# A change to a kernel

A Trainium2 kernel in raw Bass. Each change is traced through the code before it is run; then its result is given, and at the end why.

## The inputs

From the reference program:

~~~python
kernel_name = 'mk_decoder_postln_d2_seqx_r4_49c775'
~~~

The reference program's inputs, by name, type and shape:

~~~text
x: float32 [16, 128, 256]
ctx_1024: float32 [16, 128, 256]
L0_attn_w1_w: float32 [256, 256]
L0_attn_w1_b: float32 [256]
L0_attn_v1_w: float32 [256, 256]
L0_attn_v1_b: float32 [256]
L0_attn_w2_w: float32 [256, 256]
L0_attn_w2_b: float32 [256]
L0_attn_conv_w: float32 [256, 1, 3]
L0_attn_A: float32 [256, 16]
L0_attn_B_ssm: float32 [256, 16]
L0_attn_C_ssm: float32 [256, 16]
L0_attn_D_ssm: float32 [256]
L0_xattn_Wq: float32 [256, 256]
L0_xattn_Wk: float32 [256, 256]
L0_xattn_Wv: float32 [256, 256]
L0_xattn_Wo: float32 [256, 256]
L0_xattn_bo: float32 [256]
L0_ffn_Wr: float32 [256, 16]
L0_ffn_br: float32 [16]
L0_ffn_W1: float32 [16, 256, 1024]
L0_ffn_b1: float32 [16, 1024]
L0_ffn_W2: float32 [16, 1024, 256]
L0_ffn_b2: float32 [16, 256]
L1_attn_ln1_g: float32 [256]
L1_attn_ln1_b: float32 [256]
L1_attn_Wk: float32 [256, 256]
L1_attn_Wv: float32 [256, 256]
L1_attn_Wr: float32 [256, 256]
L1_attn_Wo: float32 [256, 256]
L1_attn_time_decay: float32 [256]
L1_attn_time_first: float32 [256]
L1_attn_mix_k: float32 [256]
L1_attn_mix_v: float32 [256]
L1_attn_mix_r: float32 [256]
L1_attn_ln2_g: float32 [256]
L1_attn_ln2_b: float32 [256]
L1_attn_Wfk: float32 [256, 1024]
L1_attn_Wfv: float32 [1024, 256]
L1_attn_Wfr: float32 [256, 256]
L1_xattn_gamma_x: float32 [256]
L1_xattn_beta_x: float32 [256]
L1_xattn_gamma_l: float32 [256]
L1_xattn_beta_l: float32 [256]
L1_xattn_Wq: float32 [256, 512]
L1_xattn_Wkv: float32 [256, 1024]
L1_xattn_Wo: float32 [512, 256]
L1_ffn_gate_weight: float32 [32, 256]
L1_ffn_gate_bias: float32 [32]
L1_ffn_w_gate: float32 [32, 256, 128]
L1_ffn_w_up: float32 [32, 256, 128]
L1_ffn_w_down: float32 [32, 128, 256]
L1_ffn_shared_w_gate: float32 [256, 128]
L1_ffn_shared_w_up: float32 [256, 128]
L1_ffn_shared_w_down: float32 [128, 256]
L1_ffn_anchor_w_gate: float32 [16, 256, 64]
L1_ffn_anchor_w_up: float32 [16, 256, 64]
L1_ffn_anchor_w_down: float32 [16, 64, 256]
~~~

## The kernel

This version passes the check below. Parts that the changes do not touch are left out, as marked.

~~~python
from collections import deque
from contextlib import ExitStack
import numpy as np
import concourse.bass as bass
from concourse import mybir
ALU = mybir.AluOpType
ACT = mybir.ActivationFunctionType
AX = mybir.AxisListType
F32 = mybir.dt.float32
F16 = mybir.dt.float16
I32 = mybir.dt.int32
U32 = mybir.dt.uint32
NBT = 16
UNITS = ((0, 4), (4, 4), (8, 3), (11, 2), (13, 2), (15, 1))
ROOMS = (0, 0, 0, 1, 0, 2)
D = 256
EPS = 1e-5
NT0 = 47
NT1 = 127
NTA = 32
ROW0 = 2048 + 2048 + 8
ROW1 = 256 + 256 + 256
ROWX = 258
YS = 128 * (NT1 + NTA)
ROWA = 128 + 128 + 256
PIECES = ((("w1", 256), ("v1", 256), ("w2", 256)),
          (("q0", 256), ("k0", 256), ("v0", 256), ("o0", 256)),
          (("k1", 256), ("v1r", 256), ("r1", 256), ("o1", 256), ("fr", 256), ("fk", 1024)),
          (("q2", 512), ("kv2", 1024)),
          (("r0", 16), ("sg", 128), ("su", 128), ("gw", 32)))
WCOLS = {}
WIDTH = []
for _i, _piece in enumerate(PIECES):
    _at = 0
    for _n, _w in _piece:
        WCOLS[_n] = (_i, _at, _w)
        _at += _w
    WIDTH.append(_at)
VEC = ["w1_b", "v1_b", "cw0", "cw1", "cw2", "Dss", "g1", "b1", "td", "tf", "mk", "mv", "mr", "g2", "b2",
       "gx", "bx", "gl", "bl"]
CST = {}
_at = 0
# ... lines 43 to 46 left out
NC = _at
ROWS = ["w2_b", "bo", "br", "gb"]
class Engine:
    def __init__(self, sem, chained):
        self.q, self.sem, self.n, self.seen, self.chained = [], sem, 0, {}, chained
    def wait(self, *handles):
        for sem, value in handles:
            if self.seen.get(id(sem), 0) < value:
                self.seen[id(sem)] = value
                self.q.append((sem, value))
    def __call__(self, fn, *a, w=(), sig=True, free=False, **kw):
        self.wait(*w)
        if self.chained and self.n and not free:
            self.wait((self.sem, self.n))
        if sig:
            self.n += 1
            self.q.append((fn, a, kw, self.sem, 1))
        else:
            self.q.append((fn, a, kw, None, 0))
        return (self.sem, self.n)
    def dma(self, fn, out, in_, lane, w=(), **kw):
        self.wait(*w)
        if lane.n:
            self.wait((lane.sem, lane.n))
        lane.n += 16
        self.q.append((fn, (out, in_), kw, lane.sem, 16))
        return (lane.sem, lane.n)
    def gather(self, fn, out, src, idx, lane, w=()):
        self.wait(*w)
        if lane.n:
            self.wait((lane.sem, lane.n))
        lane.n += 16
        self.q.append((fn, (out, None, src, bass.IndirectOffsetOnAxis(ap=idx, axis=0)), {}, lane.sem, 16))
        return (lane.sem, lane.n)
    def scatter(self, fn, dst, idx, src, lane, w=()):
        self.wait(*w)
        if lane.n:
            self.wait((lane.sem, lane.n))
        lane.n += 16
        self.q.append((fn, (dst, bass.IndirectOffsetOnAxis(ap=idx, axis=0), src, None), {}, lane.sem, 16))
        return (lane.sem, lane.n)
    def dma_at(self, index, most, size, out, src, lane, w=()):
        self.wait(*w)
        if lane.n:
            self.wait((lane.sem, lane.n))
        lane.n += 16
        def run(eng):
            at = eng.value_load(index, min_val=0, max_val=most)
            eng.dma_start(out, src[bass.ds(at * size, size), :]).then_inc(lane.sem, 16)
        self.q.append((run,))
        return (lane.sem, lane.n)
    def copy_at(self, index, most, size, out, src, w=()):
        self.wait(*w)
        self.n += 1
        def run(eng):
            at = eng.value_load(index, min_val=0, max_val=most)
            eng.tensor_copy(out, src[:, bass.ds(at * size, size)]).then_inc(self.sem, 1)
        self.q.append((run,))
        return (self.sem, self.n)
    def emit(self, eng):
        for item in self.q:
            if len(item) == 1:
                item[0](eng)
            elif len(item) == 2:
                eng.wait_ge(item[0], item[1])
            else:
                fn, a, kw, sem, n = item
                ins = fn(*a, **kw)
                if n:
                    ins.then_inc(sem, n)
class Lane:
    def __init__(self, sem):
        self.sem, self.n = sem, 0
class Slots:
    def __init__(self, items):
        self.q = deque((i, ()) for i in items)
    def get(self):
        return self.q.popleft()
    def put(self, item, *handles):
        self.q.append((item, handles))
def pipeline(items, every=1):
    live, items, n = [], deque(items), 0
    while items or live:
        if items and n % every == 0:
            live.append(items.popleft())
        live = [g for g in live if next(g, "end") != "end"]
        n += 1
def build(nc, ins, out):
    with ExitStack() as ctx:
        nsem = [0]
        def sem():
            nsem[0] += 1
            return ctx.enter_context(nc.semaphore(f"s{nsem[0]}"))
        T = Engine(sem(), False)
        V = Engine(sem(), True)
        A = Engine(sem(), False)
        G = Engine(sem(), True)
        S = Engine(sem(), False)
        v, a, p, t, s = nc.vector, nc.scalar, nc.gpsimd, nc.tensor, nc.sync
        arena = ctx.enter_context(nc.sbuf_tensor("arena", [128, 53200], F32))
        top, limit = [0], [53200]
        banks = [ctx.enter_context(nc.psum_tensor(f"bank{i}", [128, 512], F32)) for i in range(8)]
        def alloc(n):
            at = top[0]
            top[0] += (n + 15) // 16 * 16
            assert top[0] <= limit[0], top[0]
            return arena[:, at:at + n]
        def view(ap, off, dims, p0=0, p1=128):
            base = ap[p0:p1, off:off + 1]
            return bass.AP(tensor=base.tensor, offset=base.offset, ap=[list(base.ap[0])] + [list(d) for d in dims])
        def barrier():
            marks = [(e.sem, e.n) for e in (T, V, A, G)]
            for e in (T, V, A, G, S):
                e.wait(*marks)
        def mm(o, l, r, start, stop, w=(), sig=False):
            return T(t.matmul, o, l, r, start=start, stop=stop, w=w, sig=sig, skip_group_check=True)
        def tr(o, i, idn, w=(), sig=False):
            return T(t.transpose, o, i, idn, w=w, sig=sig)
        def sbc(e, n):
            return e[:, n:n + 1]
        X = alloc(16 * D)
        XT = alloc(2 * 2048)
        vec = alloc(2 * len(VEC))
        cst = alloc(NC)
        rows = alloc(D * len(ROWS))
        abc = alloc(96)
        wo2_at = top[0]
        wo2 = alloc(4 * D)
        wfv = alloc(8 * D)
        wsd = alloc(D)
        b2r = alloc(D)
        stats = Slots([alloc(48) for _ in range(6)])
        W, marks = [None] * 5, [0] * 6
        for i in (4, 3, 2, 1, 0):
            marks[i + 1] = top[0]
            W[i] = alloc(2 * WIDTH[i])
        marks[0] = top[0]
        def wcol(name, kc, c0=0, n=None):
            i, at, width = WCOLS[name]
            n = width if n is None else n
            return W[i][:, kc * WIDTH[i] + at + c0:kc * WIDTH[i] + at + c0 + n]
        def vcol(name, kc):
            i = 2 * VEC.index(name) + kc
            return vec[:, i:i + 1]
        def cc(name, i=0, n=None):
            at, width = CST[name]
            return cst[:, at + i:at + i + (width - i if n is None else n)]
        def row(name, dims, n=0):
            return view(rows, D * ROWS.index(name) + n, dims)
        ident = cc("ident")
        xv = ins["x"].rearrange("(g b t) f -> g t b f", g=4, b=4)
        cv = ins["ctx"].rearrange("(g b t) f -> g t b f", g=4, b=4)
        def load_w(i):
            return S.dma(s.dma_start, view(W[i], 0, [[WIDTH[i], 2], [1, WIDTH[i]]]), ins[f"w{i}"].rearrange("(k p) n -> p k n", p=128), Lane(sem()))
        h_abc = S.dma(s.dma_start, abc[:, 0:96], ins["abc"], Lane(sem()))
        h_vec = S.dma(s.dma_start, vec[:, 0:2 * len(VEC)], ins["vec"], Lane(sem()))
        h_cst = S.dma(s.dma_start, cst, ins["cst"], Lane(sem()))
        h_x, h_w = [], [None] * 5
        for g in range(4):
            h_x.append(S.dma(s.dma_start, view(X, g * 1024, [[256, 4], [1, 256]]), xv[g], Lane(sem())))
            if g == 0:
                h_w[0] = load_w(0)
        h_rows = S.dma(s.dma_start, rows, ins["rows"], Lane(sem()))
        for e in (T, V, A, G):
            e.wait(h_cst)
        ps = Slots(range(8))
        def bank(i):
            return banks[i][:, :]
# ... lines 215 to 231 left out
        def to_feature(src, w, nb=4, nk=2):
            got = []
            for kc in range(nk):
                bk, bw = ps.get()
                T.wait(*w, *bw)
                for b in range(nb):
                    h = tr(bank(bk)[:, b * 128:(b + 1) * 128], src(b, kc), ident, sig=(b == nb - 1))
                got.append((kc, bk, h))
            return got
        top[0] = marks[0]
        P = alloc(4096)
        tmpA = alloc(32)
        K = alloc(2 * 256)
# ... lines 245 to 250 left out
        kd = nc.dram_tensor("kd", [256, 256], F32, kind="Internal").ap()
# ... lines 252 to 276 left out
        def load_toeplitz(q):
            tb, tw = mP.get()
            src = bass.AP(tensor=kd.tensor, offset=q * 16 * 256, ap=[[1, 128], [256, 16], [1, 128]])
            return tb, S.dma(s.dma_start, view(tb, 0, [[128, 16], [1, 128]]), src, lanes[q % 5], w=[h_kd, *tw])
        toeplitz = deque(load_toeplitz(q) for q in range(5))
        def phase_a(g):
# ... lines 283 to 331 left out
            yield
        pipeline([phase_a(g) for g in range(4)])
        T.wait(*h_xc.values(), h_pad)
        ssm_h = []
        turned = cy
        def state_space(q):
# ... lines 338 to 359 left out
            yield
        pipeline([state_space(q) for q in range(16)])
        for i in (1, 4, 2):
            h_w[i] = load_w(i)
        h_late = [S.dma(s.dma_start, view(wo2, 0, [[256, 4], [1, 256]]), ins["wo2"].rearrange("(k p) n -> p k n", p=128), Lane(sem())),
                  S.dma(s.dma_start, view(wfv, 0, [[256, 8], [1, 256]]), ins["wfv"].rearrange("(k p) n -> p k n", p=128), Lane(sem())),
                  S.dma(s.dma_start, wsd, ins["wsd"], Lane(sem())),
                  S.dma(s.dma_start, b2r[0:16, :], ins["b2"], Lane(sem()))]
        h_w[3] = load_w(3)
        zt = Slots([P[:, i * 1024:(i + 1) * 1024] for i in range(2)])
        h_x1 = {}
        def phase_b(g):
# ... lines 372 to 388 left out
                ps.put(bk, hv)
            zt.put(z, h)
            yield
            h_x1[g] = yield from layernorm(lambda b: X[:, g * 1024 + b * 256:g * 1024 + b * 256 + 256], lambda b: X[:, g * 1024 + b * 256:g * 1024 + b * 256 + 256], 4)
            yield
        pipeline([phase_b(g) for g in range(4)])
        barrier()
        top[0] = 50912
        mx, posi0, held = alloc(128), alloc(32), alloc(2048)
        yg = Slots([held[:, i * 256:(i + 1) * 256] for i in range(8)])
        lg, pr, mi, idf, sm1 = (held[:, at:at + n] for at, n in ((0, 256), (256, 256), (512, 128), (640, 32), (672, 64)))
        OH = held[:, 736:992].bitcast(F16)
        xd0 = nc.dram_tensor("xd0", [2048, 256], F32, kind="Internal").ap()
        h_xd = []
        top[0], limit[0] = marks[1], 50912
        none = alloc(1462)
        V(v.memset, none, 0.0, free=True)
        xs1 = nc.dram_tensor("xs1", [(32 * 17 + 1) * 128, ROWX], F32, kind="Internal").ap()
        xsa = nc.dram_tensor("xsa", [(16 * 17 + 1) * 128, ROWX], F32, kind="Internal").ap()
        ys1 = nc.dram_tensor("ys1", [YS + 7 * 2048, 256], F32, kind="Internal").ap()
        fills = deque([(xsa, 2176 * e, 2176) for e in range(16)] + [(xs1, 2176 * e, 2176) for e in range(32)] + [(xsa, 16 * 2176, 128), (xs1, 32 * 2176, 128)])
        fl = [Lane(sem()) for _ in range(3)]
        h_fill = []
        def fill_zeros(src, width, w):
            if fills:
                dst, at, n = fills.popleft()
                k = n // 128 * ROWX // width
                to = bass.AP(tensor=dst.tensor, offset=at * ROWX, ap=[[k * width, 128], [width, k], [1, width]])
                h_fill.append(S.dma(s.dma_start, to, view(src, 0, [[0, k], [1, width]]), fl[len(h_fill) % 3], w=[w]))
        ctxb = Slots([alloc(1024) for _ in range(2)])
        cT = Slots([alloc(1024) for _ in range(2)])
        qm = Slots([alloc(2048) for _ in range(2)])
        kT = Slots([alloc(1024) for _ in range(2)])
        Vb = Slots([alloc(4 * 512) for _ in range(2)])
        oT = Slots([alloc(1024) for _ in range(2)])
        pe = Slots([alloc(512) for _ in range(8)])
        mq = Slots([alloc(128) for _ in range(3)])
        mT = Slots([alloc(128) for _ in range(2)])
        rc = Slots([alloc(256) for _ in range(2)])
        sel = alloc(576)
        h_sel = S.dma(s.dma_start, sel, ins["sel"], Lane(sem()))
        clane = [Lane(sem()) for _ in range(2)]
        for i in range(2):
            vb, _ = Vb.get()
# ... lines 433 to 438 left out
        def softmax_block(bk, h, nh, nk, m, mo):
            V(v.tensor_reduce, m[:, mo:mo + nh], view(bank(bk), 0, [[nk, nh], [1, nk]]), AX.X, ALU.max, w=[h], free=True)
            b1, bw = sb.get()
            h = V(v.tensor_tensor, view(b1, 0, [[nk, nh], [1, nk]]), view(bank(bk), 0, [[nk, nh], [1, nk]]), view(m, mo, [[1, nh], [0, nk]]), ALU.subtract, w=bw)
            ps.put(bk, h)
            yield
            h = A(a.activation, b1, b1, ACT.Exp, w=[h])
            return b1, h
        def turn_block(b1, h):
            bk, bw = ps.get()
            T.wait(h, *bw)
            for j in range(4):
                h = tr(bank(bk)[:, j * 128:(j + 1) * 128], b1[:, j * 128:(j + 1) * 128], ident, sig=(j == 3))
            sb.put(b1, h)
            b2, bw = pt.get()
            h = A(a.activation, b2, bank(bk), ACT.Copy, w=[h, *bw])
            ps.put(bk, h)
            return b2, h
        C = [dict() for _ in range(4)]
        def xrow(g):
            return lambda b: X[:, (4 * g + b) * 256:(4 * g + b) * 256 + 256]
        def load_c(g):
            cb, cw = ctxb.get()
            C[g]["ctx"] = cb, S.dma(s.dma_start, view(cb, 0, [[256, 4], [1, 256]]), cv[g], clane[g % 2], w=cw)
        def pre_c(g):
            c = C[g]
# ... lines 465 to 513 left out
        def parts(g, b):
            q, k = C[g]["q"], C[g]["k"]
            keys = [[k[32 * r:32 * r + 32, m * 512 + b * 128:m * 512 + b * 128 + 128] for r in range(4)] for m in range(2)]
            ques = [[q[32 * r:32 * r + 32, j * 512 + b * 128:j * 512 + b * 128 + 128] for r in range(4)] for j in range(4)]
            return keys, ques
        def four():
            got = [ps.get() for _ in range(4)]
            for _, bw in got:
                T.wait(*bw)
            return [i for i, _ in got]
# ... lines 524 to 538 left out
        def turned_max(m, hm):
            bk, bw = ps.get()
            h = tr(bank(bk)[:, 0:128], m, ident, w=[hm, *bw], sig=True)
            mq.put(m, h)
            mt, w = mT.get()
            hm = A(a.activation, mt, bank(bk)[:, 0:128], ACT.Copy, w=[h, *w])
            ps.put(bk, hm)
            return mt, hm
# ... lines 547 to 592 left out
        def logits(c0, nb, name, E, hx):
            for kc, bk, h in to_feature(lambda b, kc: X[:, (c0 + b) * 256 + kc * 128:(c0 + b) * 256 + kc * 128 + 128], [hx], nb):
                h = A(a.activation, XT[:, kc * 2048 + c0 * 128:kc * 2048 + (c0 + nb) * 128], bank(bk)[:, 0:128 * nb], ACT.Copy, w=[h])
                ps.put(bk, h)
            yield
            bk, bw = ps.get()
            T.wait(h, *bw)
            for b in range(nb):
                c = c0 + b
                for kc in range(2):
                    h = mm(bank(bk)[:, b * E:b * E + E], XT[:, kc * 2048 + c * 128:kc * 2048 + c * 128 + 128], wcol(name, kc), kc == 0, kc == 1, sig=(b == nb - 1 and kc == 1))
            return bk, h
        def choose_c(g):
            h_xd.append(S.dma(s.dma_start, xd0[512 * g:512 * g + 512, :].rearrange("(c p) f -> p c f", p=128), view(X, g * 1024, [[256, 4], [1, 256]]), Lane(sem()), w=[h_x1[g]]))
            T.wait(h_w[4])
            bk, h = yield from logits(4 * g, 4, "r0", 16, h_x1[g])
            l3, p3 = view(lg, 64 * g, [[16, 4], [1, 16]]), view(pr, 64 * g, [[16, 4], [1, 16]])
            h = V(v.tensor_tensor, l3, view(bank(bk), 0, [[16, 4], [1, 16]]), row("br", [[0, 4], [1, 16]]), ALU.add, w=[h, h_rows])
# ... lines 611 to 620 left out
            for fn, d in ((v.max, None), (v.max_index, mi.bitcast(U32))):
                for c in range(4 * g, 4 * g + 4):
                    if d is None:
                        V(fn, mx[:, 8 * c:8 * c + 8], pr[:, 16 * c:16 * c + 16], free=c > 4 * g)
                    else:
                        V(fn, d[:, 8 * c:8 * c + 8], mx[:, 8 * c:8 * c + 8], pr[:, 16 * c:16 * c + 16], free=c > 4 * g)
            V(v.tensor_copy, view(idf, 8 * g, [[2, 4], [1, 2]]), view(mi.bitcast(U32), 32 * g, [[8, 4], [1, 2]]))
            C[g]["oh"] = V(v.tensor_tensor, view(OH, 128 * g, [[16, 8], [1, 16]]), view(idf, 8 * g, [[1, 8], [0, 16]]), view(cc("iota"), 0, [[0, 8], [1, 16]]), ALU.is_equal)
        def post_c(g):
# ... lines 630 to 632 left out
            for b2 in range(2):
# ... lines 634 to 643 left out
                yield
            h_x1[g] = yield from layernorm(xrow(g), xrow(g), 4)
            yield
            yield from choose_c(g)
            yield
        def nothing():
            yield
        for g in range(2):
            load_c(g)
        for _ in pre_c(0):
            pass
        pre, post, es, slot = None, None, None, [0]
        def fill():
            if post:
                next(post, None)
            if pre and slot[0] % 3 != 2:
                next(pre, None)
            slot[0] += 1
        for n in range(16):
            g, b = n // 4, n % 4
            if b == 0:
                for _ in pre or ():
                    pass
                pre, slot[0] = (pre_c(g + 1) if g < 3 else None), 0
            m, hm = maxima(g, b)
            if n:
                values((n - 1) // 4, (n - 1) % 4, es)
            fill()
            if n and b == 0:
                for _ in post or ():
                    pass
                post = post_c(g - 1)
            for _ in range(1 + n % 2):
                fill_zeros(none, 1462, hm)
            mt, hm = turned_max(m, hm)
            fill()
            es = powers(g, b, mt, hm)
            fill()
        values(3, 3, es)
        for _ in post:
            pass
        for _ in post_c(3):
            pass
        barrier()
        top[0] = marks[2]
        tri16 = alloc(64).bitcast(F16)
        ones16 = alloc(64).bitcast(F16)
        def route(E, KK, NT, OH, oh_h, keep, spare, big, o):
            for n, sz in (("posi", 16 * KK), ("exp", NT), ("gidx", NT)):
                o[n] = o[n] if n in o else keep(sz)
            first = spare(48 * E)
            o["ex"], o["cs"], o["t16"] = (first[:, i * 16 * E:(i + 1) * 16 * E] for i in range(3))
            for n, sz in (("ti", E), ("te", E),
                          ("pos", 16 * KK), ("hl", 16 * KK), ("cmp", NT), ("iok", 64 * KK)):
                o[n] = spare(sz)
            iok = o["iok"].bitcast(F16)
            V(v.tensor_copy, tri16, cc("tri"))
            V(v.tensor_copy, ones16, cc("ones"), free=True)
            hm = V(v.tensor_copy, view(iok, 0, [[KK, 128], [1, KK]]), view(cc("iota"), 0, [[1, 128], [0, KK]]), free=True)
            b1, w1 = ps.get()
            b2, w2 = ps.get()
            T.wait(hm, oh_h, *w1, *w2)
            for lhs, bk in ((ones16, b2), (tri16, b1)):
                for kk in range(KK):
                    h = mm(bank(bk)[:, 0:16 * E], lhs, view(OH, kk * E, [[KK * E, 16], [1, E]]), kk == 0, kk == KK - 1, sig=True)
                if bk == b2:
                    h2 = h
            yield
            ec = [[16, E], [1, 16]]
            V(v.tensor_copy, view(o["cs"], 0, ec), view(bank(b2), 0, [[1, E], [E, 16]]), w=[h2])
# ... lines 714 to 718 left out
            V(v.tensor_reduce, o["ti"], view(o["t16"], 0, ec), AX.X, ALU.add)
            h1 = V(v.tensor_tensor_scan, o["te"], cc("ones", 0, E), o["ti"], 0.0, ALU.mult, ALU.add)
            yield
            b3, w3 = ps.get()
            h3 = tr(bank(b3)[0:E, 0:128], o["te"], ident, w=[h1, *w3], sig=True)
            V(v.tensor_tensor, o["ti"], o["te"], o["ti"], ALU.subtract)
            ex3 = view(o["ex"], 0, [[1, 16], [16, E]])
            V(v.scalar_tensor_tensor, ex3, view(o["ti"], 0, [[0, 16], [1, E]]), 128.0, ex3, ALU.mult, ALU.add)
            hb = V(v.tensor_tensor, ex3, view(bank(b1), 0, [[E, 16], [1, E]]), ex3, ALU.add, w=[h])
            ps.put(b1, hb)
            ps.put(b2, hb)
            h3 = V(v.tensor_scalar, o["cmp"][0:E, :], cc("iota", 0, NT)[0:E, :], bank(b3)[0:E, 0:1], None, ALU.is_ge, w=[h3])
            h3 = mm(bank(b3)[:, 128:128 + NT], cc("ones")[0:E, :], o["cmp"][0:E, :], True, True, w=[h3], sig=True)
            yield
            V(v.tensor_tensor, view(big, 0, [[KK * E, 16], [E, KK], [1, E]]), view(OH, 0, [[KK * E, 16], [E, KK], [1, E]]), view(o["ex"], 0, [[1, 16], [0, KK], [16, E]]), ALU.mult)
            yield
            V(v.tensor_reduce, o["pos"], view(big, 0, [[E, 16 * KK], [1, E]]), AX.X, ALU.add)
            yield
            pi, ti, hl = o["posi"].bitcast(I32), o["pos"].bitcast(I32), o["hl"].bitcast(F16)
            n = 16 * KK
            V(v.tensor_copy, pi, o["pos"])
            V(v.tensor_scalar, ti, pi, 7, None, ALU.logical_shift_right)
            V(v.tensor_copy, hl[:, 0:n], ti)
            V(v.tensor_scalar, ti, pi, 127, None, ALU.bitwise_and)
            V(v.tensor_copy, hl[:, n:2 * n], ti)
            o["hexp"] = V(v.tensor_scalar, o["exp"].bitcast(I32), bank(b3)[:, 128:128 + NT], float(E - 1), None, ALU.min, w=[h3])
            ps.put(b3, o["hexp"])
            yield
            n_in = min(3, 48 * E // (128 * KK))
            bufs = Slots([first[:, i * 128 * KK:(i + 1) * 128 * KK] for i in range(n_in)] + [spare(128 * KK) for _ in range(3 - n_in)])
            bk, bw = ps.get()
            T.wait(*bw)
            todo = None
            def products(c, b, lo, hi, h, h0):
                T.wait(h, h0)
                for kk in range(KK):
                    h = mm(bank(bk)[:, 0:NT], view(lo, kk, [[KK, 128]]), view(hi, kk, [[KK, NT]]), c == 0 and kk == 0, c == 15 and kk == KK - 1, sig=True)
                bufs.put(b, h)
                return h
            for c in range(16):
                if todo:
                    products(*todo)
                b, w = bufs.get()
                lo, hi = b.bitcast(F16)[:, 0:128 * KK], b.bitcast(F16)[:, 128 * KK:(128 + NT) * KK]
                h = V(v.tensor_tensor, view(hi, 0, [[KK, NT], [1, KK]]), view(iok, 0, [[KK, NT], [1, KK]]), view(hl, c * KK, [[0, NT], [1, KK]]), ALU.is_equal, w=w, free=c > 0)
                h0 = V(v.tensor_tensor, view(lo, 0, [[KK, 128], [1, KK]]), view(iok, 0, [[KK, 128], [1, KK]]), view(hl, n + c * KK, [[0, 128], [1, KK]]), ALU.is_equal, free=True)
                h = A(a.activation, hi, hi, ACT.Copy, scale=cc("tok", c, 1), w=[h])
                todo = (c, b, lo, hi, h, h0)
                yield
            h = products(*todo)
            o["h"] = V(v.tensor_copy, o["gidx"].bitcast(I32), bank(bk)[:, 0:NT], w=[h], free=True)
            ps.put(bk, o["h"])
            yield
        ys0 = nc.dram_tensor("ys0", [NT0 * 128, 256], F32, kind="Internal").ap()
        Gm = alloc(256)
        GT = XT[:, 0:2048]
        h = C[3]["oh"]
        r = {"posi": posi0}
        r["big"] = alloc(512)
        for _ in route(16, 2, NT0, OH, h, alloc, alloc, r["big"], r):
            pass
        V(v.tensor_tensor, view(r["big"], 0, [[32, 16], [16, 2], [1, 16]]), view(OH, 0, [[32, 16], [16, 2], [1, 16]]), view(mx, 0, [[8, 16], [1, 2], [0, 16]]), ALU.mult)
        hg = V(v.tensor_reduce, Gm.rearrange("p (c e) -> p c e", c=16), view(r["big"], 0, [[32, 16], [1, 16], [16, 2]]), AX.X, ALU.add)
        for g in range(4):
            bk, bw = ps.get()
            T.wait(hg, *bw)
            for b in range(4):
                h = tr(bank(bk)[0:16, b * 128:(b + 1) * 128], Gm[:, (4 * g + b) * 16:(4 * g + b) * 16 + 16], ident, sig=(b == 3))
            h_gt = V(v.tensor_copy, GT[0:16, g * 512:(g + 1) * 512], bank(bk)[0:16, :], w=[h], free=True)
            ps.put(bk, h_gt)
        wring = Slots([alloc(ROW0) for _ in range(5)])
        xring = Slots([alloc(256) for _ in range(5)])
        xtr = Slots([alloc(256) for _ in range(2)])
        hr = Slots([XT[:, 2048:3072], XT[:, 3072:4096], alloc(1024)])
        yr = Slots([alloc(256) for _ in range(3)])
        wl = [Lane(sem()) for _ in range(8)]
        xl = [Lane(sem()) for _ in range(8)]
        yl = [Lane(sem()) for _ in range(3)]
        G.wait(r["h"], *h_xd)
        S.wait(r["hexp"])
        exps, gidx = r["exp"].bitcast(I32), r["gidx"].bitcast(I32)
        wbank = ins["bank0"]
        h_ys, first = [], []
        def tile0(i):
            wt, ww = wring.get()
            hw = S.dma_at(exps[0:1, i:i + 1], 15, 128, wt, wbank, wl[i % 5], w=[*ww, *first[i - 1:i]])
            xt_, xw = xring.get()
            hx = G.gather(p.indirect_dma_start, xt_, xd0, gidx[:, i:i + 1], xl[i % 5], w=xw)
            if i < 4:
                first.append(hx)
            yield
            yield
            bk, bw = ps.get()
            T.wait(hx, *bw)
            for j in range(2):
                h = tr(bank(bk)[:, j * 128:(j + 1) * 128], xt_[:, j * 128:(j + 1) * 128], ident, sig=(j == 1))
            xring.put(xt_, h)
            xt2, xw = xtr.get()
            h = V(v.tensor_copy, xt2, bank(bk)[:, 0:256], w=[h, *xw], free=True)
            ps.put(bk, h)
            yield
            T.wait(h, hw)
            hb, hbw = hr.get()
            for mg in range(2):
                bk, bw = ps.get()
                T.wait(*bw)
                hs = []
                for m in range(4):
                    mm_ = 4 * mg + m
                    for j in range(2):
                        h = mm(bank(bk)[:, m * 128:(m + 1) * 128], wt[:, 1024 * j + 128 * mm_:1024 * j + 128 * mm_ + 128], xt2[:, j * 128:(j + 1) * 128], j == 0, j == 1, sig=(m == 3 and j == 1))
                for m in range(4):
                    mm_ = 4 * mg + m
                    o_, i_ = hb[:, mm_ * 128:(mm_ + 1) * 128], bank(bk)[:, m * 128:(m + 1) * 128]
                    if mg:
                        hh = V(v.tensor_scalar, o_, i_, sbc(wt, 4096 + mm_), 0.0, ALU.add, ALU.max, w=[h, *hbw], free=True)
                    else:
                        hh = A(a.activation, o_, i_, ACT.Relu, bias=sbc(wt, 4096 + mm_), w=[h, *hbw])
                if mg:
                    h1 = hh
                else:
                    h0 = hh
                ps.put(bk, hh)
            xtr.put(xt2, h)
            yield
            yield
            bk, bw = ps.get()
            T.wait(h0, h1, *bw)
            for m in range(8):
                h = mm(bank(bk)[:, 0:256], hb[:, m * 128:(m + 1) * 128], wt[:, 2048 + m * 256:2048 + m * 256 + 256], m == 0, m == 7, sig=(m == 7))
            wring.put(wt, h)
            hr.put(hb, h)
            yb, yw = yr.get()
            h = A(a.activation, yb, bank(bk)[:, 0:256], ACT.Copy, w=[h, *yw])
            ps.put(bk, h)
            h = S.dma(s.dma_start, ys0[i * 128:(i + 1) * 128, :], yb, yl[i % 3], w=[h])
            yr.put(yb, h)
            h_ys.append(h)
            yield
        pipeline([tile0(i) for i in range(NT0)])
        for e in (T, V, A, G):
            e.wait(*h_ys[-3:])
        G.wait(*h_ys)
        barrier()
        cl = [Lane(sem()) for _ in range(8)]
        posi = posi0.bitcast(I32)
        def comb0(g):
            got = {}
            for b in range(4):
                c = 4 * g + b
                for kk in range(2):
                    buf, w = yg.get()
                    got[b, kk] = (buf, G.gather(p.indirect_dma_start, buf, ys0, posi[:, 2 * c + kk:2 * c + kk + 1], cl[2 * b + kk], w=w))
                if b == 1:
                    yield
            yield
            hx = []
            for b2 in range(2):
                bk, bw = ps.get()
                T.wait(h_gt, *bw, *h_late)
                for b in range(2):
                    c = 4 * g + 2 * b2 + b
                    h = mm(bank(bk)[:, b * 256:(b + 1) * 256], GT[0:16, c * 128:(c + 1) * 128], b2r[0:16, :], True, True, sig=(b == 1))
                xx = X[:, g * 1024 + b2 * 512:g * 1024 + b2 * 512 + 512]
# ... lines 883 to 891 left out
            yield
            yield from layernorm(xrow(g), xrow(g), 4)
        top[0] = marks[2]
        dec = alloc(1024)
        sm2 = alloc(32)
        xnb = Slots([alloc(1024) for _ in range(2)])
        XN = Slots([alloc(2 * 516) for _ in range(2)])
# ... lines 899 to 906 left out
        XI = Slots([alloc(1024) for _ in range(2)])
        kk_ = Slots([alloc(4096)])
        rl = Slots([alloc(512) for _ in range(3)])
        th = Slots([alloc(512) for _ in range(2)])
        none = alloc(ROWX)
        V(v.memset, none, 0.0, free=True)
        tdc = [vec[:, 2 * VEC.index("td"):2 * VEC.index("td") + 2]]
        h = A(a.activation, sm2[:, 0:2], tdc[0], ACT.Exp)
# ... lines 915 to 919 left out
        for _ in range(2):
# ... lines 921 to 923 left out
        def affine(src, hs, gn, bn):
            xn, xw = XN.get()
            for kc, bk, h in to_feature(src, [hs]):
                hn = V(v.tensor_scalar, view(xn, 516 * kc + 1, [[129, 4], [1, 128]]), view(bank(bk), 0, [[128, 4], [1, 128]]), vcol(gn, kc), vcol(bn, kc), ALU.mult, ALU.add, w=[h, *xw], free=True)
                ps.put(bk, hn)
            return xn, hn, h
        def phase_e(g):
            xg = lambda b: X[:, (4 * g + b) * 256:(4 * g + b) * 256 + 256]
            yield from comb0(g)
            xb, xw = xnb.get()
            h = yield from layernorm(xg, lambda b: xb[:, b * 256:(b + 1) * 256], 4, w=xw)
            fill_zeros(none, ROWX, (V.sem, V.n))
            yield
            fill_zeros(none, ROWX, (T.sem, T.n))
            xn, hn, h = affine(lambda b, kc: xb[:, b * 256 + kc * 128:b * 256 + kc * 128 + 128], h, "g1", "b1")
            xnb.put(xb, h)
            mixed = []
# ... lines 941 to 1070 left out
        pipeline([phase_e(g) for g in range(4)], every=2)
# ... lines 1072 to 1074 left out
        XB = Slots([alloc(6 * ROWX) for _ in range(2)])
        wd = alloc(224)
        h_wd = S.dma(s.dma_start, wd, ins["wd"], Lane(sem()))
        def chooser(nb):
            got = [alloc(n * nb) for n in (32, 32, 32, 4, 16, 16, 4, 8, 8, 6)] + [alloc(96 * nb).bitcast(F16), alloc(8 * nb).bitcast(F16)]
            return got + [alloc(192 * nb), alloc(32), alloc(nb), alloc(32 * nb), alloc(16 * nb), alloc(7 * nb)]
# ... lines 1081 to 1095 left out
        LT = Slots([alloc(2048) for _ in range(2)])
# ... lines 1097 to 1106 left out
        F = [dict() for _ in range(4)]
        FB = [dict() for _ in range(16)]
# ... lines 1109 to 1186 left out
        def half_f(g, b, hf):
# ... lines 1188 to 1222 left out
            for e, hn in es:
                bk, bw = ps.get()
                T.wait(hn, *bw)
                for i in range(4):
                    h = tr(bank(bk)[:, i * 128:(i + 1) * 128], e[:, i * 128:(i + 1) * 128], ident, sig=(i == 3))
# ... lines 1228 to 1332 left out
        def place(c0, nb, hx, hp, ht):
# ... lines 1334 to 1339 left out
            hc = A(a.activation, view(b, 256, [[ROWX, nb], [1, 2]]), view(wd, 14 * c0 + 12, [[14, nb], [1, 2]]), ACT.Copy, w=[h_wd])
            hs = [G.scatter(p.indirect_dma_start, xsa, at[:, 6 * nb + c:6 * nb + c + 1], b[:, ROWX * c:ROWX * c + ROWX], sl[c], w=[hc, hp]) for c in range(nb)]
            h_sa.extend(hs)
            XB.put(b, *hs)
            yield
            for c in range(nb):
# ... lines 1346 to 1349 left out
                for kk in range(6):
                    hs.append(G.scatter(p.indirect_dma_start, xs1, at[:, 6 * c + kk:6 * c + kk + 1], b[:, ROWX * kk:ROWX * kk + ROWX], sl[kk], w=[hc, hp]))
                    if kk % 2:
                        yield
# ... lines 1354 to 1371 left out
        def post_f(g, b):
# ... lines 1373 to 1382 left out
            yield
            h = yield from layernorm(lambda _b: xg, lambda _b: xg, 1)
            yield
            for u, (c0, nb) in enumerate(UNITS):
                if c0 + nb == 4 * g + b + 1:
                    yield from choose_f(u, c0, nb, h)
                    yield
        items = [pre_f(0)] + [nothing() for _ in range(7)] + [keys_f(0, 0)] + [nothing() for _ in range(6)]
        last = None
        for g in range(4):
            for b in range(4):
                blocks = [half_f(g, b, 0), half_f(g, b, 1)]
                n = 4 * g + b + 1
                blocks.insert(0, keys_f(n // 4, n % 4) if n < 16 else nothing())
                blocks.insert(2, post_f(*last) if last else nothing())
                if b == 0 and g < 3:
                    blocks.insert(2, pre_f(g + 1))
                items += blocks
                last = (g, b)
        WB = arena[:, marks[4]:marks[4] + 32 * ROW1]
        h_wb, r1 = [], {}
        def load_experts():
            i = len(h_wb)
            h_wb.append(S.dma(s.dma_start, view(WB, 4 * i * ROW1, [[ROW1, 4], [1, ROW1]]), ins["bank1"][512 * i:512 * (i + 1), :].rearrange("(e p) n -> p e n", p=128), Lane(sem()), w=[r1["h"]] if i >= 4 else ()))
        def early():
            yield
            S.wait((T.sem, T.n), (V.sem, V.n), (A.sem, A.n), (G.sem, G.n))
            for i in range(4):
                load_experts()
        pipeline(items + [nothing() for _ in range(3)] + [early(), post_f(*last)] + [nothing() for _ in range(5)] + [shared(g) for g in range(4)])
        for _ in placing[-1]:
            pass
        barrier()
        limit[0] = 45216
        top[0] = marks[4] + 32 * ROW1
        old = arena[:, wo2_at:wo2_at + 3072]
        aring = Slots([old[:, i * ROWA:(i + 1) * ROWA] for i in range(6)] + [spare])
        yr = Slots([alloc(256) for _ in range(4)])
        xring = Slots([alloc(ROWX) for _ in range(6)])
        wbufs = [alloc(ROW1) for _ in range(3)]
        aring.put(wbufs[2][:, 0:ROWA])
        xt4 = Slots(range(2))
        xtr = Slots([rooms[0][12][:, i * 256:(i + 1) * 256] for i in range(3)])
        hr = Slots([rooms[0][0], rooms[0][1]])
        twd = alloc(2 * (NTA + NT1))
        def tables(E, NT, run, o):
            cnt, t16, ti, te = alloc(E), sh1[:, 0:16 * E], alloc(E), alloc(E)
            o["exp"], o["blk"] = alloc(NT), alloc(NT)
            V(v.scalar_tensor_tensor, cnt, cc("iota", 0, E), -2176.0, run, ALU.mult, ALU.add)
            V(v.tensor_tensor, view(t16, 0, [[16, E], [1, 16]]), view(cnt, 0, [[1, E], [0, 16]]), view(cc("iota128"), 0, [[0, E], [1, 16]]), ALU.is_gt)
            V(v.tensor_reduce, ti, view(t16, 0, [[16, E], [1, 16]]), AX.X, ALU.add)
            h = V(v.tensor_tensor_scan, te, cc("ones", 0, E), ti, 0.0, ALU.mult, ALU.add)
            yield
            bk, bw = ps.get()
            T.wait(h, *bw)
            tr(bank(bk)[0:E, 0:128], te, ident)
            h = tr(bank(bk)[0:E, 128:256], ti, ident, sig=True)
            tT, cmp_ = sh2[0:E, 0:256], sh2[0:E, 256:256 + NT]
            h = V(v.tensor_copy, tT, bank(bk)[0:E, 0:256], w=[h])
            ps.put(bk, h)
            h = V(v.tensor_scalar, cmp_, cc("iota", 0, NT)[0:E, :], tT[:, 0:1], None, ALU.is_ge)
            yield
            bk, bw = ps.get()
            T.wait(h, *bw)
            mm(bank(bk)[:, 0:NT], cc("ones")[0:E, :], cmp_, True, True)
            h = mm(bank(bk)[:, 128:128 + NT], tT[:, 128:256], cmp_, True, True, sig=True)
            j = sh3[:, 0:NT]
            V(v.tensor_tensor, j, cc("iota", 0, NT), bank(bk)[:, 128:128 + NT], ALU.subtract, w=[h])
            V(v.tensor_scalar, o["exp"].bitcast(I32), bank(bk)[:, 0:NT], float(E - 1), None, ALU.min, free=True)
            h = V(v.scalar_tensor_tensor, j, bank(bk)[:, 0:NT], 17.0, j, ALU.mult, ALU.add)
            ps.put(bk, h)
            o["h"] = V(v.tensor_scalar, o["blk"].bitcast(I32), j, 17.0 * E, None, ALU.min)
            yield
        sh1, sh2, sh3 = (WB[:, 24576 - 512 * (i + 1):24576 - 512 * i] for i in range(3))
        ra = {}
        h_y = []
        xl1, yl1 = [Lane(sem()) for _ in range(6)], [Lane(sem()) for _ in range(4)]
        def scale_row(n, xt_, hx):
            tw = twd[:, 2 * n:2 * n + 2]
            V(v.tensor_copy, tw[:, 0:1], xt_[:, 256:257], w=[hx], free=True)
            return tw, V(v.scalar_tensor_tensor, tw.bitcast(I32)[:, 1:2], cc("part"), 128.0 * n, xt_[:, 257:258], ALU.add, ALU.max, free=True)
        def send(n, tw, yb, h, hd):
            h = G.scatter(p.indirect_dma_start, ys1, tw.bitcast(I32)[:, 1:2], yb, yl1[n % 4], w=[h, hd])
            yr.put(yb, h)
            h_y.append(h)
        def anchors(i):
            exps, blks = ra["exp"].bitcast(I32), ra["blk"].bitcast(I32)
            two = (2 * i, 2 * i + 1)
            xs = []
            for n in two:
                xt_, xw = xring.get()
                xs.append((xt_, S.dma_at(blks[0:1, n:n + 1], 17 * 16, 128, xt_[:, 0:ROWX], xsa, xl1[n % 6], w=[ra["h"], *xw])))
            yield
            ws = []
            for n in two:
                wt, ww = aring.get()
                E = S if n % 4 == 3 else A
                ws.append((wt, E.dma_at(exps[0:1, n:n + 1], 15, 128, wt[:, 0:ROWA], ins["banka"], wl[n % 8], w=[ra["h"], *ww])))
            if i % 2 and len(h_wb) < 8:
                load_experts()
            yield
# ... lines 1484 to 1489 left out
            tws = []
            for n, (xt_, hx) in zip(two, xs):
                tws.append(scale_row(n, xt_, hx))
                xring.put(xt_, h, tws[-1][1])
# ... lines 1494 to 1518 left out
            for k, n in enumerate(two):
                tw, hd = tws[k]
                yb, yw = yr.get()
                if k:
                    h = V(v.tensor_scalar, yb, bank(got[k][0])[:, 0:256], tw[:, 0:1], None, ALU.mult, w=[hs[k], hd, *yw], free=True)
                else:
                    h = A(a.activation, yb, bank(got[k][0])[:, 0:256], ACT.Copy, scale=tw[:, 0:1], w=[hs[k], hd, *yw])
                ps.put(got[k][0], h)
                send(n, tw, yb, h, hd)
            yield
        def tile1(i, n):
            exps, blks = r1["exp"].bitcast(I32), r1["blk"].bitcast(I32)
            xt_, xw = xring.get()
            hx = S.dma_at(blks[0:1, i:i + 1], 17 * 32, 128, xt_[:, 0:ROWX], xs1, xl1[n % 6], w=[r1["h"], *xw])
            yield
            yield
            bk, bw = ps.get()
            T.wait(hx, *bw)
            for j in range(2):
                h = tr(bank(bk)[:, j * 128:(j + 1) * 128], xt_[:, j * 128:(j + 1) * 128], ident, sig=(j == 1))
            tw, hd = scale_row(n, xt_, hx)
            xring.put(xt_, h, hd)
            xt2, xw = xtr.get()
            h = A(a.activation, xt2, bank(bk)[:, 0:256], ACT.Copy, w=[h, *xw])
            ps.put(bk, h)
            yield
            wt, ww = wring.get()
            hw = V.copy_at(exps[0:1, i:i + 1], 31, ROW1, wt, WB, w=[*ww, *h_wb])
            yield
            bk, bw = ps.get()
            T.wait(h, hw, *bw)
            for u in range(2):
                for j in range(2):
                    h = mm(bank(bk)[:, u * 128:(u + 1) * 128], wt[:, (2 * u + j) * 128:(2 * u + j) * 128 + 128], xt2[:, j * 128:(j + 1) * 128], j == 0, j == 1, sig=(u == 1 and j == 1))
            xtr.put(xt2, h)
            hb, hbw = hr.get()
            h = A(a.activation, hb, bank(bk)[:, 0:128], ACT.Silu, w=[h, *hbw])
            yield
            h = V(v.tensor_tensor, hb, bank(bk)[:, 128:256], hb, ALU.mult, w=[h], free=True)
            ps.put(bk, h)
            yield
            bk, bw = ps.get()
            h = mm(bank(bk)[:, 0:256], hb, wt[:, 512:768], True, True, w=[h, *bw], sig=True)
            wring.put(wt, h)
            hr.put(hb, h)
            yb, yw = yr.get()
            h = A(a.activation, yb, bank(bk)[:, 0:256], ACT.Copy, scale=tw[:, 0:1], w=[h, hd, *yw])
            ps.put(bk, h)
            send(n, tw, yb, h, hd)
            yield
        for _ in tables(16, NTA, runa, ra):
            pass
        S.wait(*h_sa)
        items = [tables(32, NT1, run1, r1)]
        pipeline(items + [anchors(i) for i in range(NTA // 2)])
        assert len(h_sh) == 4 and len(h_wb) == 8
        S.wait(*h_s1)
        V.wait(r1["h"])
        wring = Slots([])
        for _ in range(2):
            n4, w = xt4.get()
            wring.put(wbufs[n4], *w)
        wring.put(wbufs[2], *[h for _, w in aring.q for h in w])
        for b, w in (XB.get(), XB.get()):
            for i in range(2):
                wring.put(b[:, i * ROW1:(i + 1) * ROW1], *w)
        pipeline([tile1(i, NTA + i) for i in range(NT1)])
        S.wait(*h_y)
        S.wait((V.sem, V.n))
        yg = Slots([WB[:, i * 1792:(i + 1) * 1792] for i in range(6)])
        acc = Slots([xtr.get()[0] for i in range(3)])
        cl = [Lane(sem()) for _ in range(6)]
        ol = [Lane(sem()) for _ in range(3)]
        h_out = []
        def comb1(c):
            b, w = yg.get()
            hb = S.dma(s.dma_start, b, ys1[YS + 896 * c:YS + 896 * (c + 1), :].rearrange("(p k) f -> p (k f)", k=7), cl[c % 6], w=w)
            yield
            yield
            yield
            yield
            xx = X[:, c * 256:(c + 1) * 256]
            ht = G(p.tensor_tensor, b[:, 1536:1792], b[:, 1280:1536], b[:, 1536:1792], ALU.add, w=[hb])
            bk, bw = ps.get()
            T.wait(hb, h_sh[c // 4], *h_late, *bw)
            mm(bank(bk)[:, 0:256], ident, xx, True, False)
            mm(bank(bk)[:, 0:256], XT[:, c * 128:(c + 1) * 128], wsd, False, False)
            for kk in range(5):
# ... lines 1607 to 1611 left out
            ac, aw = acc.get()
            h = yield from layernorm(lambda b: xx, lambda b: ac, 1, w=[hx, *aw])
            h = S.dma(s.dma_start, out[c * 128:(c + 1) * 128, :], ac, ol[c % 3], w=[h])
            acc.put(ac, h)
            h_out.append(h)
            yield
        pipeline([comb1(c) for c in range(16)])
        S.wait(*h_out)
        block = ctx.enter_context(nc.Block())
        @block.sync
        def _(e):
            S.emit(e)
        @block.tensor
        def _(e):
            T.emit(e)
        @block.vector
        def _(e):
            V.emit(e)
        @block.scalar
        def _(e):
            A.emit(e)
        @block.gpsimd
        def _(e):
            G.emit(e)
def constants():
    c = np.zeros((128, NC), np.float32)
    def put(name, val):
        at, w = CST[name]
        c[:, at:at + w] = val
    r = np.arange(128)
    put("ident", np.eye(128))
# ... lines 1643 to 1658 left out
def destinations():
    r = np.arange(128)
    wd = np.zeros((128, 16, 7, 2), np.float32)
    wd[:, :, 6, 0] = 0.1
    wd[:, :, :, 1] = YS + 896 * np.arange(16)[None, :, None] + 7 * r[:, None, None] + np.arange(7)[None, None, :]
    return wd.reshape(128, 224)
def selectors():
    r = np.arange(128)
    lines = (r[:, None] % 32 == np.arange(4)[None, :])[:, :, None].repeat(128, 2).reshape(128, 512)
    halves = np.broadcast_to(np.arange(32)[None, :] < 16, (128, 32))
    return np.concatenate([lines, halves, ~halves], 1).astype(np.float32)
def kernel(**inputs):
    import concourse.bacc as bacc
    from concourse.bass_utils import run_bass_kernel_spmd as run
    I = {k: np.asarray(x) for k, x in inputs.items()}
    cat = lambda xs: np.ascontiguousarray(np.concatenate(xs, 1))
# ... lines 1675 to 1703 left out
    ins = {k: nc.dram_tensor(f"in_{k}", x.shape, mybir.dt.from_np(x.dtype), kind="ExternalInput").ap() for k, x in arrays.items()}
    out = nc.dram_tensor("out_x", (2048, 256), F32, kind="ExternalOutput").ap()
# ... lines 1706 to 1709 left out
~~~

## The check

Each version is built for the chip and then run in the instruction-level simulator with its race detector on. The run must end, and the outputs must be finite and agree with the reference within bounds. A version can fail by a data race, a semaphore race, a deadlock, NaN or inf, wrong values, a read of memory that it has not written, or a refusal by the build. The simulator fills memory that was never written with NaN and refuses most reads of bytes that still belong to an earlier tile.

## Change 1, to the kernel above

~~~diff
--- before.py
+++ after.py
@@ -1,5 +1,5 @@
 from collections import deque
-from contextlib import ExitStack
+from contextlib import ExitStack, contextmanager
 import numpy as np
 import concourse.bass as bass
 from concourse import mybir
@@ -18,6 +18,8 @@
 NT0 = 47
 NT1 = 127
 NTA = 32
+LIKELY0 = 41
+LIKELY1 = 114
 ROW0 = 2048 + 2048 + 8
 ROW1 = 256 + 256 + 256
 ROWX = 258
@@ -103,12 +105,22 @@
             eng.tensor_copy(out, src[:, bass.ds(at * size, size)]).then_inc(self.sem, 1)
         self.q.append((run,))
         return (self.sem, self.n)
-    def emit(self, eng):
-        for item in self.q:
+    def emit(self, eng, q=None):
+        for item in self.q if q is None else q:
             if len(item) == 1:
                 item[0](eng)
             elif len(item) == 2:
                 eng.wait_ge(item[0], item[1])
+            elif len(item) == 6:
+                count, least, most, body, had, gets = item
+                at = eng.value_load(count, min_val=0, max_val=most)
+                with eng.If(at > least):
+                    self.emit(eng, body)
+                with eng.Else():
+                    if gets:
+                        if had:
+                            eng.wait_ge(self.sem, had)
+                        eng.sem_inc(self.sem, gets)
             else:
                 fn, a, kw, sem, n = item
                 ins = fn(*a, **kw)
@@ -162,6 +174,18 @@
             return T(t.matmul, o, l, r, start=start, stop=stop, w=w, sig=sig, skip_group_check=True)
         def tr(o, i, idn, w=(), sig=False):
             return T(t.transpose, o, i, idn, w=w, sig=sig)
+        @contextmanager
+        def where_more(count, least, most, h):
+            engines = (T, V, A, G, S)
+            outer = []
+            for e in engines:
+                e.wait(h)
+                outer.append((e.q, e.n, dict(e.seen)))
+                e.q = []
+            yield
+            for e, (q, n, seen) in zip(engines, outer):
+                q.append((count, least, most, e.q, n, e.n - n))
+                e.q, e.seen = q, seen
         def sbc(e, n):
             return e[:, n:n + 1]
         X = alloc(16 * D)
@@ -689,7 +713,7 @@
         tri16 = alloc(64).bitcast(F16)
         ones16 = alloc(64).bitcast(F16)
         def route(E, KK, NT, OH, oh_h, keep, spare, big, o):
-            for n, sz in (("posi", 16 * KK), ("exp", NT), ("gidx", NT)):
+            for n, sz in (("posi", 16 * KK), ("exp", NT), ("gidx", NT), ("n", 1)):
                 o[n] = o[n] if n in o else keep(sz)
             first = spare(48 * E)
             o["ex"], o["cs"], o["t16"] = (first[:, i * 16 * E:(i + 1) * 16 * E] for i in range(3))
@@ -766,6 +790,7 @@
                 todo = (c, b, lo, hi, h, h0)
                 yield
             h = products(*todo)
+            o["hn"] = V(v.tensor_copy, o["n"].bitcast(I32), o["te"][:, E - 1:E])
             o["h"] = V(v.tensor_copy, o["gidx"].bitcast(I32), bank(bk)[:, 0:NT], w=[h], free=True)
             ps.put(bk, o["h"])
             yield
@@ -855,7 +880,15 @@
             yr.put(yb, h)
             h_ys.append(h)
             yield
-        pipeline([tile0(i) for i in range(NT0)])
+        pipeline([tile0(i) for i in range(LIKELY0)])
+        with where_more(r["n"].bitcast(I32)[0:1, 0:1], LIKELY0, NT0, r["hn"]):
+            kept = wl
+            wl, xl, yl = ([Lane(sem()) for _ in range(n)] for n in (5, 5, 3))
+            pipeline([tile0(i) for i in range(LIKELY0, NT0)])
+            V.wait(*h_ys[LIKELY0:])
+            V(v.memset, r["exp"][:, 0:1], 0.0)
+        wl = kept
+        del h_ys[LIKELY0:]
         for e in (T, V, A, G):
             e.wait(*h_ys[-3:])
         G.wait(*h_ys)
@@ -1427,11 +1460,12 @@
         twd = alloc(2 * (NTA + NT1))
         def tables(E, NT, run, o):
             cnt, t16, ti, te = alloc(E), sh1[:, 0:16 * E], alloc(E), alloc(E)
-            o["exp"], o["blk"] = alloc(NT), alloc(NT)
+            o["exp"], o["blk"], o["n"] = alloc(NT), alloc(NT), alloc(1)
             V(v.scalar_tensor_tensor, cnt, cc("iota", 0, E), -2176.0, run, ALU.mult, ALU.add)
             V(v.tensor_tensor, view(t16, 0, [[16, E], [1, 16]]), view(cnt, 0, [[1, E], [0, 16]]), view(cc("iota128"), 0, [[0, E], [1, 16]]), ALU.is_gt)
             V(v.tensor_reduce, ti, view(t16, 0, [[16, E], [1, 16]]), AX.X, ALU.add)
             h = V(v.tensor_tensor_scan, te, cc("ones", 0, E), ti, 0.0, ALU.mult, ALU.add)
+            o["hn"] = V(v.tensor_copy, o["n"].bitcast(I32), te[:, E - 1:E])
             yield
             bk, bw = ps.get()
             T.wait(h, *bw)
@@ -1582,7 +1616,15 @@
         for b, w in (XB.get(), XB.get()):
             for i in range(2):
                 wring.put(b[:, i * ROW1:(i + 1) * ROW1], *w)
-        pipeline([tile1(i, NTA + i) for i in range(NT1)])
+        pipeline([tile1(i, NTA + i) for i in range(LIKELY1)])
+        known = len(h_y)
+        with where_more(r1["n"].bitcast(I32)[0:1, 0:1], LIKELY1, NT1, r1["hn"]):
+            xl1, yl1 = [Lane(sem()) for _ in range(6)], [Lane(sem()) for _ in range(4)]
+            pipeline([tile1(i, NTA + i) for i in range(LIKELY1, NT1)])
+            V.wait(*h_y[known:])
+            V(v.memset, r1["exp"][:, 0:1], 0.0)
+        del h_y[known:]
+        barrier()
         S.wait(*h_y)
         S.wait((V.sem, V.n))
         yg = Slots([WB[:, i * 1792:(i + 1) * 1792] for i in range(6)])
~~~

### Trace

1. The hunks, in order:
   - `contextmanager` is imported, and `LIKELY0 = 41`, `LIKELY1 = 114` are added.
   - `emit` gains a six-field item: load a count, run a body under `If`, otherwise add `gets` to the engine semaphore.
   - `where_more` collects each engine's queue into such an item.
   - `route` gets `o["n"]` (one column) and `o["hn"]`, copied from `o["te"]`.
   - tile0 is split at 41, with 13 new lanes, a V wait and a memset of exp column 0.
   - `tables` gets `o["n"]` and `o["hn"]`.
   - tile1 is split at 114, with 10 new lanes, a V wait, a memset and a `barrier()`.

2. Item lengths. Ordinary instructions have 5 fields, waits 2, dynamic runs 1 and the new item 6. No collision occurs. `emit(eng, body)` recurses over the saved body list, and `q is None` separates that from the outer call. An empty body is an empty list, not None, so it does not recurse into `self.q`. This closes.

3. Do semaphore counts agree on both paths? Take T with `had = n0` and `gets = k`. In `If`, k signalling instructions raise T.sem to n0+k. In `Else`, `wait_ge(self.sem, n0)` comes first and then `sem_inc(self.sem, k)`. The wait means every earlier signalled instruction has completed, so the sequencer's add cannot overtake one in flight. The Trainium skill warns that a sequencer increment does not prove completion of earlier engine work; that wait supplies the proof. For S, `n` stays 0, since DMAs count on lanes, so `gets` is 0 and nothing is added. G also adds nothing in either body, because gathers and scatters count on lanes.

4. Can waits learned only in the body be wrongly elided later? `outer.append((e.q, e.n, dict(e.seen)))` copies `seen` after `e.wait(h)`, and `e.q, e.seen = q, seen` restores it. Later waits are therefore emitted again. `e.n` stays advanced, which matches both paths.

5. Can a lane increment from the body be awaited outside it? Tile0 body: `xl`, `yl`, `wl` are fresh. Tile 41 uses wl[1], xl[1], yl[2]; tile 43 uses wl[3] and yl[1]; tile 46 uses wl[1] at 32 and yl[1] at 32. `wl = kept` restores the eight lanes that `anchors` indexes by `n % 8`. `del h_ys[LIKELY0:]` removes handles 41 to 46, so `G.wait(*h_ys)` names only unconditional stores. The printed `yr`, `xring`, `wring` and `hr` are rebuilt later. `ps` keeps only engine handles, which both paths reach. This closes with no hang.

6. Is `first` safe? For i = 41, `first[40:41]` is empty because only four handles exist. The `i < 4` append is not met in the body.

7. Does completion of the conditional stores reach the readers of ys0? V waits on all six handles, then runs the memset, which increments V.sem. `barrier()` makes every engine wait for V.n. The memset writes exp column 0, which S read in tile 0. V has waited for stores that S issued after that read, so the write is ordered.

8. Is the count right? `te` is an inclusive scan over E experts, so `te[:, E-1]` is the number of tiles. The bound for tile0 is 4096/128 + 15 = 47, equal to `NT0`. With six choices per token, tile1 has 12288/128 + 31 = 127, equal to `NT1`. In `route`, the `ti` subtraction writes `ti` and leaves `te` whole, and `te` has its own spare range. The copy converts fp32 to int32 on V, chained behind the scan. Partition 0 suffices, since `cmp` also takes the counts from a transposed column 0. With at = 41, `at > least` is false and tiles 0 to 40 cover all rows. With 42, the body runs. Rows of skipped tiles are never named by a valid `posi`.

9. Is tile1 equal in this respect? Empty tiles map to the zero block and send to scrap rows `part + 128n` below YS. Skipping them leaves only scrap unwritten, and comb1 reads from YS upward. `send` reads `yl1` and `tile1` reads `xl1` from the enclosing scope, so the new lists apply. For i = 114, n = 146: xl1[2] and yl1[2], each first at 16. At i = 120, xl1[2] waits 16 and then rises to 32.

10. Are the buffers reused after tile1 covered? `xtr.get()[0]` discards handles; the added `barrier()` joins T, V, A and G at counts that include the body. S waits for them too, before writing `yg` over WB. V waited on the deleted `h_y` entries, and the barrier carries that on.

11. Space. `route` adds 16 words in a phase with the total 47712 + NC against 50912. In the last phase the two `n` fields add 32 words: 13840 + NC + 24576 + 5280 + 464 + 32 = 44192 + NC against 45216, so NC must be at most 1024. The passing code already required rounded NC of at most 1056. The lines that define NC are left out. The printed names (ident, tri, ones, iota, tok, iota128, part) suggest roughly 550 columns plus unseen ones. The total cannot be formed fully.

12. Who overwrites the new count word? The offsets from marks[2] are 128 (tri16, ones16), 384 (Gm), 896 (big), 944 (exp), 992 (gidx), so `n` is word 992. After the tile0 phase, `dec = alloc(1024)` from marks[2] covers it. T, V and A signal after their count loads. S and G have `gets = 0`, and on the skip path neither signals between its load and the barrier. A write to dec word 992 would then have no semaphore edge from the loads of S and G. The load follows S's issue of tile 40's store, whose roughly 2 µs completion T, V, A and G await, so the stale order is remote in time. The write itself is in lines left out, and whether a sequencer register load is checked this way is not shown.

13. Semaphore total: 23 more. The printed ones come to about 100, and the limit in the Trainium skill is 256. Not pressing. Both `value_load` and `If` are now used on T and G as well; the Trainium skill does not state a restriction.

14. Weighing. Counts, lanes, restored knowledge and store completion all close. The riskiest new access is the count load on S and G against reuse of word 992. The awaited stores `h_ys[-3:]` separate them in time only, and the overwriting line is unseen. The NC margin is a smaller doubt. The printed lines show no certain fault, so a pass is forecast, with a data race as the main alternative.

Verdict before the run: it passes the check (chance of passing: 60 in 100).

### Result

The version failed with a data race.

~~~text
RaceCondition: Single-core race (core 0)
WRITE(arena) without proper synchronization with prior op READ(arena) which is Pool_sequencer instruction #171, but this WRITE is only synchronized with Pool_sequencer instructions through #170.
Prior Instruction I-22652 :  PL TensorLoad out=[R[Pool_tmp_load_arena_22651]] in=[dt.int32@arena_set+23248:[[53200, 1], [1, 1]]] 
Current Instruction I-13632 : DVE Memset wait:S[s2]>=701 out=[dt.float32@arena_set+22256:[[53200, 128], [1, 1024]]] mode=Const constant=0  update:S[s2]++1
~~~

## Trying a fix

Step 12 found this: 23248 - 22256 = 992, the word of `n` under `dec`. The printed Pool read #171 is G's count load; V's memset is ordered only through #170. A word that nothing rewrites removes the hazard for G and S alike, without new semaphore edges.

~~~diff
--- before.py
+++ after.py
@@ -191,5 +191,5 @@
         X = alloc(16 * D)
         XT = alloc(2 * 2048)
-        vec = alloc(2 * len(VEC))
+        vec = alloc(2 * len(VEC) + 1)
         cst = alloc(NC)
         rows = alloc(D * len(ROWS))
@@ -799,5 +799,5 @@
         GT = XT[:, 0:2048]
         h = C[3]["oh"]
-        r = {"posi": posi0}
+        r = {"posi": posi0, "n": vec[:, 2 * len(VEC):2 * len(VEC) + 1]}
         r["big"] = alloc(512)
         for _ in route(16, 2, NT0, OH, h, alloc, alloc, r["big"], r):
~~~

`VEC` has 19 names, so `vec` grows from 38 to 39 columns, and `alloc` rounds both to 48: no address moves. The load of `vec` fills columns 0 to 37 only, so column 38 is written once, by the count copy. `route` keeps a supplied `n`. The tile1 count has its own word above `WB`, which no printed line reuses. Remaining doubts are an unseen use of column 38 and a later fault in the conditional bodies that this race hid. Chance of passing: 72 in 100.

The patched version passed the check.

The run confirms that moving the count word removes the race; the patched version was not run on a chip. It does not show which branch ran, nor test S's load alone. The patch cures the fault, costs one padding column and adds no wait. "no address moves" holds for `vec` only: allocations after `gidx` in `route` start 16 words lower. An increment after each load, awaited by V, is another place to mend.

## Why change 1 failed

The rule, that a sequencer's read needs an edge before another engine's overwrite, comes from the message. `value_load` raises no semaphore, and G adds nothing to its own semaphore between its load and `barrier()`, which waits only for the counts in `e.n`. Before the change G loaded no count, and S's loads of `exps` were each followed by DMAs whose completion reached V through the tile's stores.

On a chip nothing orders the two either, but this memset writes 0, which picks the same `Else`, and tile 40's store normally lies between. Other writes to `dec` are not printed, so harm is unclear.

The trace in hindsight. Step 12 reached the exact cause, then discounted it with "the stale order is remote in time", and step 14 forecast a pass because the awaited stores "separate them in time only". Distance in time is not an edge, and the check runs a race detector. Its sentence that the load follows S's issue of tile 40's store holds only for S's own load: G's load follows tile 40's gather in G's queue, and nothing orders it against that store. The printed lines made the risk plain: `dec` is allocated over the word, and an allocated buffer is there to be written.

Step 11 left NC open. The memset's start at `marks[2]` = 21520 + NC gives 736 rounded, so the last phase totals 44928 of 45216 and fits. S's load has the same gap, though the message names only Pool; the patched version removes it for both by moving the word.

To carry over. When a branch makes every engine load a count from memory, treat each load as a read that needs a semaphore edge before another engine reuses the word, or keep the count in a word that is never reused. On an engine whose skip path increments nothing, a barrier over semaphore counts does not provide the edge.
